# A change to a kernel

A Trainium2 kernel in Tile for eight cores. Each change is traced through the code before it is run; then its result is given, and at the end why.

## The inputs

From the reference program:

~~~python
kernel_name = 'mk_macaron_d1_jaxref_r4_af1aa5'
~~~

The reference program's inputs, by name, type and shape, before any split over the cores:

~~~text
L0_attn_x: bfloat16 [16, 1024, 256]
L0_attn_norm_w: bfloat16 [256]
L0_attn_w_in: bfloat16 [256, 1024]
L0_attn_conv_w: bfloat16 [512, 1, 4]
L0_attn_conv_b: bfloat16 [512]
L0_attn_w_x: bfloat16 [512, 48]
L0_attn_w_dt: bfloat16 [16, 512]
L0_attn_b_dt: bfloat16 [512]
L0_attn_A_log: bfloat16 [512, 16]
L0_attn_D: bfloat16 [512]
L0_attn_w_out: bfloat16 [512, 256]
L0_ffn_w_gate: bfloat16 [704, 256]
L0_ffn_w_up: bfloat16 [704, 256]
L0_ffn_w_down: bfloat16 [256, 704]
~~~

## The kernel

This version passes the check below.

~~~python
from concourse import bass, mybir
F32 = mybir.dt.float32
BF = mybir.dt.bfloat16
U16 = mybir.dt.uint16
I16 = mybir.dt.int16
F16 = mybir.dt.float16
RND = 1.5 * 2.0**32
A = mybir.AluOpType
AF = mybir.ActivationFunctionType
X = mybir.AxisListType.X
G = 4
AHEAD = 1500
CM = (1, 1, 1, 0)
CHUNKS = ((0, 0, 512), (1, 0, 512), (0, 512, 512), (1, 512, 512))
DM = 256
DI = 512
NS = 16
FI = 704
RMS_EPS = 1.1920928955078125e-07
def input_shard_spec():
    return {"L0_attn_x": (("core_a", "core_b", "hbm"), None, None)}
def kernel(tc, ins, outs):
    nc = tc.nc
    v, g_, s, pe = nc.vector, nc.gpsimd, nc.scalar, nc.tensor
    x_in = ins["L0_attn_x"]
    out = outs[0]
    import contextlib
    with contextlib.ExitStack() as st:
        cp = st.enter_context(tc.tile_pool(name="const", bufs=1))
        wp = st.enter_context(tc.tile_pool(name="work", bufs=2))
        ps = st.enter_context(tc.psum_pool(name="ps", bufs=2))
        dr = st.enter_context(tc.tile_pool(name="dr", bufs=2, space=bass.MemoryType.DRAM))
        ident = cp.tile([128, 128], BF, name="ident")
        v.memset(ident[:], 1.0)
        g_.affine_select(out=ident[:], in_=ident[:], compare_op=A.is_equal, fill=0.0, base=0, pattern=[[-1, 128]], channel_multiplier=1)
        mhalf = cp.tile([128, 2, G], F32, name="mhalf")
        v.memset(mhalf[:], -0.5)
        def quant(src, shape3, tag, bufs, ttag=None, stag=None, floor=1e-12, scale_eng=None, norm_eng=None):
            gg, J, B = shape3
            xn = wp.tile([128, gg, J, B], BF, name="xn", tag=tag, bufs=bufs)
            v.tensor_scalar(xn[:].bitcast(U16), src.bitcast(U16), 0x7FFF, None, A.bitwise_and)
            m8 = wp.tile([128, gg, J // 2, B], BF, name="m8", tag=ttag or tag + "t", bufs=4 if ttag else 2)
            v.tensor_tensor(m8[:], xn[:, :, 0:8, :], xn[:, :, 8:16, :], A.max)
            v.tensor_tensor(m8[:, :, 0:4, :], m8[:, :, 0:4, :], m8[:, :, 4:8, :], A.max)
            v.tensor_tensor(m8[:, :, 0:2, :], m8[:, :, 0:2, :], m8[:, :, 2:4, :], A.max)
            sc = wp.tile([128, 3, gg, B], BF, name="sc", tag=stag or tag + "s", bufs=2)
            v.tensor_tensor(sc[:, 0], m8[:, :, 0, :], m8[:, :, 1, :], A.max)
            v.tensor_scalar(sc[:, 1], sc[:, 0], 2.0**14 / 6.0, floor * 2.0**14, A.mult, A.max)
            with nc.allow_low_precision(reason="bf16 scale"):
                v.reciprocal(sc[:, 2], sc[:, 1])
            def bc(t):
                return t.unsqueeze(2).broadcast_to([128, gg, J, B])
            (norm_eng or v).tensor_tensor(xn[:].bitcast(F16), src, bc(sc[:, 2]), A.mult)
            v.tensor_scalar(xn[:].bitcast(I16), xn[:].bitcast(I16), RND, -RND, A.add, A.add)
            (scale_eng or v).tensor_tensor(xn[:], xn[:].bitcast(F16), bc(sc[:, 1]), A.mult)
            return xn
        wgu = cp.tile([128, 2, 2, 16, 44], BF, name="wgu")
        wd = cp.tile([128, 6, 256], BF, name="wd")
        def to_jb(wj, wr, engs):
            for i, e in enumerate(engs):
                o, r_ = wj[:, i, :, :], wr[:, i, :].rearrange("p (b j) -> p j b", j=16)
                (s.copy if e is s else e.tensor_copy)(o, r_)
        raws = {}
        def ffn_load():
            for w, key in enumerate(("L0_ffn_w_gate", "L0_ffn_w_up")):
                wr = wp.tile([128, 6, 256], BF, name="wr", tag="g", bufs=2)
                nc.sync.dma_start(out=wr[:, 0:5, :], in_=ins[key][0:640, :].rearrange("(i p) k -> p i k", p=128))
                nc.sync.dma_start(out=wr[0:64, 5, :], in_=ins[key][640:704, :])
                v.memset(wr[64:128, 5, :], 0.0)
                raws[w] = wr
            wr = wp.tile([128, 2, FI], BF, name="wr2", tag="hb", bufs=2)
            nc.sync.dma_start(out=wr[:], in_=ins["L0_ffn_w_down"][:, :].rearrange("(i p) k -> p i k", p=128))
            raws[2] = wr
        def up_weights(w, engs):
            wj = wp.tile([128, 6, 16, 16], BF, name="wj", tag="ht", bufs=3)
            to_jb(wj, raws[w], engs)
            q = quant(wj[:], (6, 16, 16), "cr", 4, "dg", "qhs")
            qf = q[:].rearrange("p i j b -> p i (j b)")
            for kt in range(2):
                pt = ps.tile([128, 704], BF, name="pt", tag="mm", bufs=2)
                for i in range(6):
                    r = 128 if i < 5 else 64
                    pe.transpose(pt[:, i * 128:i * 128 + r], qf[0:r, i, kt * 128:(kt + 1) * 128], ident[0:r, 0:r])
                s.copy(wgu[:, kt, w].rearrange("k j b -> k b j"), pt[:].rearrange("k (b j) -> k b j", j=16))
        def down_weights():
            wj = wp.tile([128, 2, 16, 44], BF, name="wj2", tag="ht", bufs=3)
            to_jb(wj, raws[2], (s, g_))
            q = quant(wj[:], (2, 16, 44), "cr", 4, "dg", "qhs")
            qf = q[:].rearrange("p i j b -> p i (j b)")
            for i in range(2):
                pt = ps.tile([128, 6, 128], BF, name="pt", tag="bv", bufs=2)
                for f in range(6):
                    r = 128 if f < 5 else 64
                    pe.transpose(pt[0:r, f, :], qf[:, i, f * 128:f * 128 + r], ident[:])
                s.copy(wd[:, 0:5, i * 128:(i + 1) * 128], pt[:, 0:5, :])
                s.copy(wd[0:64, 5, i * 128:(i + 1) * 128], pt[0:64, 5, :])
        state = cp.tile([128, 2, 4, 16], F32, name="state")
        def stats(xt, G, rms=False):
            bs = wp.tile([128, 4, 6], F32, name="bs", tag="bs", bufs=2)
            mv = wp.tile([128, 4, 2], F32, name="mv", tag="mv", bufs=2)
            for g in range(G):
                v.bn_stats(bs[:, g, :], xt[:, g, :])
            for g in range(G):
                v.bn_aggr(mv[:, g, :], bs[:, g, :])
            R = 2 if rms else 1
            rs = wp.tile([128, 2, 4], F32, name="rs", tag="rs", bufs=2)
            nm = wp.tile([128, 2, 4], F32, name="nm", tag="nm", bufs=2)
            v.tensor_scalar(rs[:, 0, 0:G], mv[:, 0:G, 1], 1e-5, None, A.add)
            if rms:
                v.tensor_scalar(rs[:, 1, 0:G], mv[:, 0:G, 1], 1.0 + RMS_EPS, 1e-5 * RMS_EPS, A.mult, A.add)
            g_.tensor_tensor(rs[:, 0:R, 0:G], rs[:, 0:R, 0:G], mhalf[:, 0:R, 0:G], A.pow)
            for r in range(R):
                v.scalar_tensor_tensor(nm[:, r, 0:G], mv[:, 0:G, 0], -1.0, rs[:, r, 0:G], A.mult, A.mult)
            return rs, nm
        def ffn_in(xt, G):
            rs, nm = stats(xt, G)
            xl = wp.tile([128, G, 16, 16], BF, name="xl", tag="xl", bufs=2)
            for g in range(G):
                s.activation(xl[:, g].rearrange("p j b -> p b j"), xt[:, g, :].rearrange("p (b j) -> p b j", j=16), AF.Identity, bias=nm[:, 0, g:g + 1], scale=rs[:, 0, g:g + 1])
            xq = quant(xl[:], (G, 16, 16), "qx", 2)
            xqf = xq[:].rearrange("p g j b -> p g (j b)")
            pt = ps.tile([128, 2, G, 128], BF, name="ptx", tag="tr", bufs=1)
            for k in range(2):
                for g in range(G):
                    pe.transpose(pt[:, k, g, :], xqf[:, g, k * 128:(k + 1) * 128], ident[:])
            xqT = wp.tile([128, 2, G, 128], BF, name="xqT", tag="xqT", bufs=2)
            s.copy(xqT[:], pt[:])
            return xqT
        group_end = []
        def together(acts, first, last):
            if group_end:
                tc.add_manual_dep(first.ins, group_end[-1].ins.name, mybir.DependencyInfo(mybir.DependencyClass.NoSync, mybir.DependencyReason.DATA), reason="groups")
            group_end.append(last)
            for i in acts:
                tc.add_manual_dep(i.ins, last.ins.name, mybir.DependencyInfo(mybir.DependencyClass.Sync, mybir.DependencyReason.DATA), reason="together")
        def ffn_up(xqT, G, alone):
            gu = wp.tile([128, G, 2, 2, 352], BF, name="gu", tag="gu", bufs=1)
            hs = []
            for g in range(G):
                if g % 2 == 0:
                    h = wp.tile([128, 2, 16, 44], BF, name="h", tag="hb", bufs=2)
                    hs.append(h)
                for hh in range(2):
                    pp = ps.tile([128, 2, 512], F32, name="pgu", tag="mm", bufs=2)
                    for w in range(2):
                        for k in range(2):
                            pe.matmul(pp[:, w, 0:352], xqT[:, k, g, :], wgu[:, k, w, hh * 8:hh * 8 + 8, :], start=k == 0, stop=k == 1)
                    if alone:
                        s.activation(gu[:, g, 0, hh], pp[:, 0, 0:352], AF.Silu)
                        v.tensor_tensor(h[:, g % 2, hh * 8:hh * 8 + 8].rearrange("p j b -> p (j b)"), gu[:, g, 0, hh], pp[:, 1, 0:352], A.mult)
                    else:
                        s.copy(gu[:, g, :, hh], pp[:, :, 0:352])
            if not alone:
                gf = gu[:].rearrange("p g w hh c -> p g w (hh c)")
                with tc.high_priority(offset=3 * AHEAD):
                    s.activation(gf[:, :, 0], gf[:, :, 0], AF.Silu)
                for i, h in enumerate(hs):
                    v.tensor_tensor(h[:].rearrange("p g j b -> p g (j b)"), gf[:, 2 * i:2 * i + 2, 0], gf[:, 2 * i:2 * i + 2, 1], A.mult)
            return hs
        def ffn_down(hs, xt, xo, alone, done=None):
            for g2, h in zip(range(0, 2 * len(hs), 2), hs):
                hq = quant(h[:], (2, 16, 44), "qh", 3, scale_eng=v if alone else g_)
                hqf = hq[:].rearrange("p g j b -> p g (j b)")
                po = ps.tile([128, 2, 256], F32, name="po", tag="y" if alone else "mm", bufs=1 if alone else 2)
                for g in range(2):
                    pt = ps.tile([128, 6, 128], BF, name="pth", tag="bv" if alone else "tr", bufs=2 if alone else 1)
                    for f in range(6):
                        r = 128 if f < 5 else 64
                        pe.transpose(pt[0:r, f, :], hqf[:, g, f * 128:f * 128 + r], ident[:])
                    hT = wp.tile([128, 6, 128], BF, name="hT", tag="hT", bufs=2)
                    cpy = v.tensor_copy if alone and g else s.copy
                    cpy(hT[:, 0:5, :], pt[:, 0:5, :])
                    cpy(hT[0:64, 5, :], pt[0:64, 5, :])
                    for f in range(6):
                        r = 128 if f < 5 else 64
                        pe.matmul(po[:, g, :], hT[0:r, f, :], wd[0:r, f, :], start=f == 0, stop=f == 5)
                v.scalar_tensor_tensor(xo[:, g2:g2 + 2, :], po[:], 0.5, xt[:, g2:g2 + 2, :], A.mult, A.add)
                if done is not None:
                    done(g2)
                    done(g2 + 1)
        tails = [cp.tile([128, 2, 3], BF, name=f"tail{i}") for i in range(2)]
        def front(x1, sq, t0, T, first=False):
            G = T // 128
            rs, nm = stats(x1, G, rms=True)
            rs1 = wp.tile([128, 4], F32, name="rs1", tag="rs1", bufs=2)
            v.tensor_scalar(rs1[:, 0:G], rs[:, 0, 0:G], 1.0, None, A.add)
            xn = wp.tile([128, G, 256], BF, name="xnm", tag="xl", bufs=2)
            base = x1
            for g in range(G):
                s.activation(xn[:, g, :], x1[:, g, :], AF.Identity, bias=nm[:, 1, g:g + 1], scale=rs[:, 1, g:g + 1])
            for g in range(G):
                g_.tensor_scalar(base[:, g, :], x1[:, g, :], rs1[:, g:g + 1], nm[:, 0, g:g + 1], A.mult, A.add)
            pt = ps.tile([128, 2, G, 128], BF, name="ptn", tag="tr", bufs=1)
            for k in range(2):
                for g in range(G):
                    pe.transpose(pt[:, k, g, :], xn[:, g, k * 128:(k + 1) * 128], ident[:])
            xnT = wp.tile([128, 2, 3 + T], BF, name="xnT", tag="xnT", bufs=2)
            if t0 == 0:
                g_.memset(xnT[:, :, 0:3], 0.0)
            else:
                g_.tensor_copy(xnT[:, :, 0:3], tails[sq][:])
            s.copy(xnT[:, :, 3:3 + T], pt[:].rearrange("p k g t -> p k (g t)"))
            if t0 + T < 1024:
                g_.tensor_copy(tails[sq][:], xnT[:, :, T:T + 3])
            us, szs, acts, mms = [], [], [], []
            pus = []
            for d2 in range(0, 4, 2):
                pu = ps.tile([128, 2, T], F32, name="pcv", tag="mm", bufs=2)
                for dt in (d2, d2 + 1):
                    for k in range(2):
                        for tap in range(4):
                            mm = pe.matmul(pu[:, dt - d2], wcv[:, k, tap, dt * 128:(dt + 1) * 128], xnT[:, k, tap:tap + T], start=(k == 0 and tap == 0), stop=(k == 1 and tap == 3))
                            mms.append(mm)
                    pus.append(pu[:, dt - d2])
            for dt in range(4):
                u = wp.tile([128, T], BF, name="u", tag="u", bufs=8)
                with tc.high_priority(offset=3 * AHEAD):
                    acts.append(s.activation(u[:], pus[dt], AF.Silu, bias=cbf[:, dt:dt + 1]))
                us.append(u)
            if not first:
                together(acts, mms[0], mms[-1])
            px = ps.tile([48, T], F32, name="px", tag="mm", bufs=2)
            for dt in range(4):
                pe.matmul(px[:], wx[:, dt, :], us[dt][:], start=dt == 0, stop=dt == 3)
            xd = wp.tile([48, T], BF, name="xd", tag="xd", bufs=1)
            s.copy(xd[:], px[:])
            cd = dr.tile([16, T], BF, name="cd", tag="cd", bufs=2)
            nc.sync.dma_start(out=cd[:], in_=xd[32:48, :])
            Cr = []
            for q in range(4):
                cr = wp.tile([128, 4, T], BF, name="cr", tag="cr", bufs=4)
                nc.sync.dma_start(out=cr[:], in_=cd[q * 4:q * 4 + 4, :].unsqueeze(0).broadcast_to([128, 4, T]))
                Cr.append(cr)
            acts, mms = [], []
            pzs = []
            for d2 in range(0, 4, 2):
                pz = ps.tile([128, 2, T], F32, name="pz", tag="mm", bufs=2)
                for dt in (d2, d2 + 1):
                    for k in range(2):
                        mms.append(pe.matmul(pz[:, dt - d2], wz[:, k, dt * 128:(dt + 1) * 128], xnT[:, k, 3:3 + T], start=k == 0, stop=k == 1))
                pzs.append(pz)
            for pz in pzs:
                sz = wp.tile([128, 2, T], BF, name="sz", tag="sz", bufs=4)
                with tc.high_priority(offset=3 * AHEAD):
                    acts.append(s.activation(sz[:], pz[:], AF.Silu))
                szs += [sz[:, 0], sz[:, 1]]
            if not first:
                together(acts, mms[0], mms[-1])
            pb = ps.tile([128, G, 16], F32, name="pb", tag="mm", bufs=2)
            for tt in range(G):
                for dt in range(4):
                    pe.matmul(pb[:, tt, :], us[dt][:, tt * 128:(tt + 1) * 128], wx[:, dt, 16:32], start=dt == 0, stop=dt == 3)
            Bt = wp.tile([128, G, 16], BF, name="Bt", tag="Bt", bufs=2)
            s.copy(Bt[:], pb[:])
            dgs = []
            for q in range(4):
                dg = wp.tile([128, G, 4, 128], BF, name="dg", tag="dg", bufs=4)
                for h in range(0, G, 2):
                    (v if first and q < 2 else g_).tensor_tensor(
                        dg[:, h:h + 2], ident[:].unsqueeze(1).unsqueeze(1).broadcast_to([128, 2, 4, 128]),
                        Bt[:, h:h + 2, q * 4:q * 4 + 4].unsqueeze(3).broadcast_to([128, 2, 4, 128]), A.mult)
                dgs.append(dg)
            dls = []
            vT = wp.tile([128, G, DI], BF, name="vT", tag="vT", bufs=2)
            acts, mms = [], []
            pds = []
            for d2 in range(0, 4, 2):
                pd = ps.tile([128, 2, T], F32, name="pd", tag="mm", bufs=2)
                for dt in (d2, d2 + 1):
                    mms.append(pe.matmul(pd[:, dt - d2], wdt[:, dt * 128:(dt + 1) * 128], xd[0:16, :], start=True, stop=True))
                    pds.append(pd[:, dt - d2])
            for dt in range(4):
                dl = wp.tile([128, T], F32, name="dl", tag="dl", bufs=8)
                with tc.high_priority(offset=3 * AHEAD):
                    acts.append(s.activation(dl[:], pds[dt], AF.Softplus, bias=b2[:, dt:dt + 1]))
                dls.append(dl)
            if not first:
                together(acts, mms[0], mms[-1])
            for dt in range(4):
                vv = wp.tile([128, T], BF, name="vv", tag="vv", bufs=2)
                v.tensor_tensor(vv[:], dls[dt][:], us[dt][:], A.mult)
                pv = ps.tile([128, G, 128], BF, name="pv", tag="tr", bufs=1)
                for tt in range(G):
                    pe.transpose(pv[:, tt, :], vv[:, tt * 128:(tt + 1) * 128], ident[:])
                s.copy(vT[:, :, dt * 128:(dt + 1) * 128], pv[:])
            return dict(us=us, szs=szs, Cr=Cr, dgs=dgs, dls=dls, vT=vT, base=base)
        cm = [0]
        def scan(f, x2, sq, t0, T):
            G = T // 128
            us, szs, Cr, dgs, dls, vT, base = (f[k] for k in ("us", "szs", "Cr", "dgs", "dls", "vT", "base"))
            pend = []
            pys = {}
            def emit_y(after):
                dt, q, gt = pend.pop(0)
                with contextlib.ExitStack() as es:
                    if after is not None:
                        es.enter_context(tc.issue_after(after))
                    if q == 0:
                        pys[dt] = ps.tile([128, T], F32, name="py", tag="y", bufs=1)
                        pe.matmul(pys[dt][:], diagD[:, dt, :], us[dt][:], start=True, stop=False)
                    es.enter_context(tc.high_priority(offset=AHEAD))
                    for i in range(4):
                        pe.matmul(pys[dt][:], ident[:], gt[:, i, :], start=False, stop=(q == 3 and i == 3))
                if q == 3:
                    v.tensor_tensor(szs[dt], szs[dt], pys[dt][:], A.mult)
            for dt in range(4):
                for q in range(4):
                    ht = wp.tile([128, 4, T], BF, name="ht", tag="ht", bufs=3)
                    for i in range(4):
                        n = q * 4 + i
                        dA = wp.tile([128, T], F32, name="dA", tag="dA", bufs=4)
                        s.activation(dA[:], dls[dt][:], AF.Exp, scale=nA[:, dt, n:n + 1])
                        pbv = ps.tile([128, T], F32, name="pbv", tag="bv", bufs=2)
                        with tc.high_priority(offset=AHEAD):
                          for tt in range(G):
                            last = pe.matmul(pbv[:, tt * 128:(tt + 1) * 128], vT[:, tt, dt * 128:(dt + 1) * 128], dgs[q][:, tt, i, :], start=True, stop=True)
                        init = 0.0 if t0 == 0 else state[:, sq, dt, n:n + 1]
                        v.tensor_tensor_scan(ht[:, i, :], dA[:], pbv[:], init, A.mult, A.add)
                        if i == 1 and len(pend) == 2:
                            emit_y(last.ins)
                    if t0 + T < 1024:
                        g_.tensor_copy(state[:, sq, dt, q * 4:q * 4 + 4], ht[:, :, T - 1])
                    gt = wp.tile([128, 4, T], BF, name="gt", tag="g", bufs=2)
                    eng = CM[cm[0] % len(CM)] and g_ or v
                    cm[0] += 1
                    with tc.high_priority(offset=AHEAD if eng is g_ else 0):
                        eng.tensor_tensor(gt[:], ht[:], Cr[q][:], A.mult)
                    pend.append((dt, q, gt))
            while pend:
                emit_y(None)
            for h in range(G // 2):
                po = ps.tile([128, 2, 256], F32, name="pop", tag="mm", bufs=2)
                for i in range(2):
                    tt = h * 2 + i
                    for dt in range(4):
                        pe.matmul(po[:, i, :], szs[dt][:, tt * 128:(tt + 1) * 128], wout[:, dt, :], start=dt == 0, stop=dt == 3)
                v.tensor_tensor(x2[:, h * 2:h * 2 + 2, :], base[:, h * 2:h * 2 + 2, :], po[:], A.add)
        def pre(sq, t0, T, first=False):
            G = T // 128
            xt = wp.tile([128, G, 256], BF, name="xt", tag="xt", bufs=2)
            nc.sync.dma_start(out=xt[:], in_=x_in[sq, t0:t0 + T, :].rearrange("(g p) d -> p g d", p=128))
            x1 = wp.tile([128, G, 256], F32, name="x1", tag="x1", bufs=4)
            if first:
                ffn_load()
                up_weights(0, (s, s, s, s, v, v))
            xqT = ffn_in(xt, G)
            if first:
                up_weights(1, (s, s, s, v, g_, g_))
            hs = ffn_up(xqT, G, first)
            if first:
                down_weights()
            ffn_down(hs, xt, x1, first)
            return x1
        def post(x2, sq, t0, T, last=False):
            G = T // 128
            ot = wp.tile([128, G, 256], BF, name="ot", tag="ot", bufs=1)
            def send(g):
                ov = out[:, t0 + g * 128:t0 + g * 128 + 128, :].rearrange("(r b) p d -> b p r d", b=2)
                ev = wp.tile([128, 8, 256], BF, name="ev", tag="cr" if last else "ev", bufs=4 if last else 1)
                with tc.collective(replica_groups=[list(range(8))], shared_outs=[ev[:]], sems=1) as cc:
                    (recv,) = cc.sems
                    inc = cc.remote_dma_broadcast_einops(ev[:], ot[:, g, :], remote_sem=recv, repeat="R p f -> S p R f")
                    cc.wait_inc(recv, inc, acquire=[ev[:]])
                nc.sync.dma_start(out=ov[sq], in_=ev[:])
            ffn_down(ffn_up(ffn_in(x2, G), G, last), x2, ot, last, send)
        order = CHUNKS
        x1_0 = pre(*order[0], first=True)
        def load(name, shape, src):
            t = cp.tile(shape, BF, name=name)
            nc.sync.dma_start(out=t[:], in_=src)
            return t
        def wload(name, shape, src):
            t = wp.tile(shape, BF, name=name, tag="ht", bufs=3)
            nc.sync.dma_start(out=t[:], in_=src)
            return t
        win = wload("win", [128, 2, 1024], ins["L0_attn_w_in"][:, :].rearrange("(k p) d -> p k d", p=128))
        wout = load("wout", [128, 4, 256], ins["L0_attn_w_out"][:, :].rearrange("(k p) d -> p k d", p=128))
        wx = load("wx", [128, 4, 48], ins["L0_attn_w_x"][:, :].rearrange("(k p) d -> p k d", p=128))
        wdt = load("wdt", [16, 512], ins["L0_attn_w_dt"][:, :])
        alog = load("alog", [128, 4, 16], ins["L0_attn_A_log"][:, :].rearrange("(k p) n -> p k n", p=128))
        nw = load("nw", [128, 2], ins["L0_attn_norm_w"][:].rearrange("(k p) -> p k", p=128))
        cb = load("cb", [128, 4], ins["L0_attn_conv_b"][:].rearrange("(k p) -> p k", p=128))
        bdt = load("bdt", [128, 4], ins["L0_attn_b_dt"][:].rearrange("(k p) -> p k", p=128))
        Dp = load("Dp", [128, 4], ins["L0_attn_D"][:].rearrange("(k p) -> p k", p=128))
        cw = wp.tile([128, 512, 4], BF, name="cw", tag="g", bufs=2)
        nc.sync.dma_start(out=cw[:], in_=ins["L0_attn_conv_w"][:, :, :].rearrange("d o k -> o d k").broadcast_to([128, 512, 4]))
        nwf = cp.tile([128, 2], F32, name="nwf")
        v.tensor_copy(nwf[:], nw[:])
        cbf = cp.tile([128, 4], F32, name="cbf")
        v.tensor_copy(cbf[:], cb[:])
        b2 = cp.tile([128, 4], F32, name="b2")
        v.tensor_scalar(b2[:], bdt[:], 2.0, None, A.mult)
        Df = cp.tile([128, 4], F32, name="Df")
        v.tensor_copy(Df[:], Dp[:])
        nA = cp.tile([128, 4, 16], F32, name="nA")
        s.activation(nA[:], alog[:], AF.Exp)
        v.tensor_scalar(nA[:], nA[:], -1.0, None, A.mult)
        diagD = cp.tile([128, 4, 128], BF, name="diagD")
        for k in range(4):
            v.tensor_scalar(diagD[:, k, :], ident[:], Df[:, k:k + 1], None, A.mult)
        wz = cp.tile([128, 2, 512], BF, name="wz")
        wcv = cp.tile([128, 2, 4, 512], BF, name="wcv")
        for k in range(2):
            v.tensor_scalar(wz[:, k, :], win[:, k, 512:1024], nwf[:, k:k + 1], None, A.mult)
            v.tensor_scalar(win[:, k, 0:512], win[:, k, 0:512], nwf[:, k:k + 1], None, A.mult)
            for tap in range(4):
                g_.tensor_tensor(wcv[:, k, tap, :], win[:, k, 0:512], cw[:, :, tap], A.mult)
        fr = {0: front(x1_0, *order[0], first=True)}
        x1s = {1: pre(*order[1])}
        x2s = {}
        n = len(order)
        for i in range(n):
            if i + 1 < n:
                fr[i + 1] = front(x1s.pop(i + 1), *order[i + 1])
            if i + 2 < n:
                x1s[i + 2] = pre(*order[i + 2])
            if i > 0:
                post(x2s.pop(i - 1), *order[i - 1])
            x2 = fr[i]["base"]
            scan(fr.pop(i), x2, *order[i])
            x2s[i] = x2
        post(x2s.pop(len(order) - 1), *order[-1], last=True)
~~~

## The check

Each version is built for the chip and then run in the instruction-level simulator with its race detector on. The run must end, and the outputs must be finite and agree with the reference within bounds. A version can fail by a data race, a semaphore race, a deadlock, NaN or inf, wrong values, a read of memory that it has not written, or a refusal by the build. The simulator fills memory that was never written with NaN and refuses most reads of bytes that still belong to an earlier tile. Tile gives a tile its slot at its first write; tiles of one tag take their slots in the order in which the code first writes them, while other ready work may be reordered; a deadlock over slots is found when the kernel is built. The race detector takes semaphore waits and drains, with what follows from them, as order. Queue order serves between TensorE's matmuls and transposes, except in the row-tile case below; on another engine it does not order a compute instruction's write after an earlier compute instruction's read, whatever the distance. It also counts as data races, when nothing orders them, two engines on one PSUM bank and 32-partition quadrant, reads included; two matmuls from different row tiles of one tiling mode into one bank and quadrant; and two Pool instructions in which different Q7 cores both read or both write the same 16 partitions, the cores being counted from each operand's start partition. A wait on an engine's compute instruction covers its earlier compute instructions. Most reads of SBUF or PSUM bytes last written under another tensor's name are refused, padding included.

## Change 1, to the kernel above

~~~diff
--- before.py
+++ after.py
@@ -114,11 +114,14 @@
             return rs, nm
         def ffn_in(xt, G):
             rs, nm = stats(xt, G)
+            yield
             xl = wp.tile([128, G, 16, 16], BF, name="xl", tag="xl", bufs=2)
             for g in range(G):
                 s.activation(xl[:, g].rearrange("p j b -> p b j"), xt[:, g, :].rearrange("p (b j) -> p b j", j=16), AF.Identity, bias=nm[:, 0, g:g + 1], scale=rs[:, 0, g:g + 1])
+            yield
             xq = quant(xl[:], (G, 16, 16), "qx", 2)
             xqf = xq[:].rearrange("p g j b -> p g (j b)")
+            yield
             pt = ps.tile([128, 2, G, 128], BF, name="ptx", tag="tr", bufs=1)
             for k in range(2):
                 for g in range(G):
@@ -134,32 +137,40 @@
             for i in acts:
                 tc.add_manual_dep(i.ins, last.ins.name, mybir.DependencyInfo(mybir.DependencyClass.Sync, mybir.DependencyReason.DATA), reason="together")
         def ffn_up(xqT, G, alone):
-            gu = wp.tile([128, G, 2, 2, 352], BF, name="gu", tag="gu", bufs=1)
-            hs = []
+            hs, gus = [], []
             for g in range(G):
                 if g % 2 == 0:
-                    h = wp.tile([128, 2, 16, 44], BF, name="h", tag="hb", bufs=2)
-                    hs.append(h)
+                    gu = wp.tile([128, 2, 2, 2, 352], BF, name="gu", tag="gu", bufs=2)
+                    gus.append(gu)
+                    if alone:
+                        hs.append(wp.tile([128, 2, 16, 44], BF, name="h", tag="hb", bufs=2))
                 for hh in range(2):
                     pp = ps.tile([128, 2, 512], F32, name="pgu", tag="mm", bufs=2)
                     for w in range(2):
                         for k in range(2):
                             pe.matmul(pp[:, w, 0:352], xqT[:, k, g, :], wgu[:, k, w, hh * 8:hh * 8 + 8, :], start=k == 0, stop=k == 1)
                     if alone:
-                        s.activation(gu[:, g, 0, hh], pp[:, 0, 0:352], AF.Silu)
-                        v.tensor_tensor(h[:, g % 2, hh * 8:hh * 8 + 8].rearrange("p j b -> p (j b)"), gu[:, g, 0, hh], pp[:, 1, 0:352], A.mult)
+                        s.activation(gu[:, g % 2, 0, hh], pp[:, 0, 0:352], AF.Silu)
+                        v.tensor_tensor(hs[-1][:, g % 2, hh * 8:hh * 8 + 8].rearrange("p j b -> p (j b)"), gu[:, g % 2, 0, hh], pp[:, 1, 0:352], A.mult)
                     else:
-                        s.copy(gu[:, g, :, hh], pp[:, :, 0:352])
+                        evac = s.copy(gu[:, g % 2, :, hh], pp[:, :, 0:352])
+                yield
             if not alone:
-                gf = gu[:].rearrange("p g w hh c -> p g w (hh c)")
-                with tc.high_priority(offset=3 * AHEAD):
-                    s.activation(gf[:, :, 0], gf[:, :, 0], AF.Silu)
-                for i, h in enumerate(hs):
-                    v.tensor_tensor(h[:].rearrange("p g j b -> p g (j b)"), gf[:, 2 * i:2 * i + 2, 0], gf[:, 2 * i:2 * i + 2, 1], A.mult)
+                gfs = [gu[:].rearrange("p g w hh c -> p g w (hh c)") for gu in gus]
+                for gf in gfs:
+                    with tc.high_priority(offset=3 * AHEAD):
+                        i = s.activation(gf[:, :, 0], gf[:, :, 0], AF.Silu)
+                    tc.add_manual_dep(i.ins, evac.ins.name, mybir.DependencyInfo(mybir.DependencyClass.NoSync, mybir.DependencyReason.DATA), reason="one load")
+                for gf in gfs:
+                    h = wp.tile([128, 2, 16, 44], BF, name="h", tag="hb", bufs=2)
+                    v.tensor_tensor(h[:].rearrange("p g j b -> p g (j b)"), gf[:, :, 0], gf[:, :, 1], A.mult)
+                    hs.append(h)
+                yield
             return hs
         def ffn_down(hs, xt, xo, alone, done=None):
             for g2, h in zip(range(0, 2 * len(hs), 2), hs):
                 hq = quant(h[:], (2, 16, 44), "qh", 3, scale_eng=v if alone else g_)
+                yield
                 hqf = hq[:].rearrange("p g j b -> p g (j b)")
                 po = ps.tile([128, 2, 256], F32, name="po", tag="y" if alone else "mm", bufs=1 if alone else 2)
                 for g in range(2):
@@ -178,10 +189,12 @@
                 if done is not None:
                     done(g2)
                     done(g2 + 1)
+                yield
         tails = [cp.tile([128, 2, 3], BF, name=f"tail{i}") for i in range(2)]
         def front(x1, sq, t0, T, first=False):
             G = T // 128
             rs, nm = stats(x1, G, rms=True)
+            yield
             rs1 = wp.tile([128, 4], F32, name="rs1", tag="rs1", bufs=2)
             v.tensor_scalar(rs1[:, 0:G], rs[:, 0, 0:G], 1.0, None, A.add)
             xn = wp.tile([128, G, 256], BF, name="xnm", tag="xl", bufs=2)
@@ -190,6 +203,7 @@
                 s.activation(xn[:, g, :], x1[:, g, :], AF.Identity, bias=nm[:, 1, g:g + 1], scale=rs[:, 1, g:g + 1])
             for g in range(G):
                 g_.tensor_scalar(base[:, g, :], x1[:, g, :], rs1[:, g:g + 1], nm[:, 0, g:g + 1], A.mult, A.add)
+            yield
             pt = ps.tile([128, 2, G, 128], BF, name="ptn", tag="tr", bufs=1)
             for k in range(2):
                 for g in range(G):
@@ -202,6 +216,7 @@
             s.copy(xnT[:, :, 3:3 + T], pt[:].rearrange("p k g t -> p k (g t)"))
             if t0 + T < 1024:
                 g_.tensor_copy(tails[sq][:], xnT[:, :, T:T + 3])
+            yield
             us, szs, acts, mms = [], [], [], []
             pus = []
             for d2 in range(0, 4, 2):
@@ -219,6 +234,7 @@
                 us.append(u)
             if not first:
                 together(acts, mms[0], mms[-1])
+            yield
             px = ps.tile([48, T], F32, name="px", tag="mm", bufs=2)
             for dt in range(4):
                 pe.matmul(px[:], wx[:, dt, :], us[dt][:], start=dt == 0, stop=dt == 3)
@@ -232,6 +248,7 @@
                 nc.sync.dma_start(out=cr[:], in_=cd[q * 4:q * 4 + 4, :].unsqueeze(0).broadcast_to([128, 4, T]))
                 Cr.append(cr)
             acts, mms = [], []
+            yield
             pzs = []
             for d2 in range(0, 4, 2):
                 pz = ps.tile([128, 2, T], F32, name="pz", tag="mm", bufs=2)
@@ -263,6 +280,7 @@
             dls = []
             vT = wp.tile([128, G, DI], BF, name="vT", tag="vT", bufs=2)
             acts, mms = [], []
+            yield
             pds = []
             for d2 in range(0, 4, 2):
                 pd = ps.tile([128, 2, T], F32, name="pd", tag="mm", bufs=2)
@@ -277,6 +295,7 @@
             if not first:
                 together(acts, mms[0], mms[-1])
             for dt in range(4):
+                yield
                 vv = wp.tile([128, T], BF, name="vv", tag="vv", bufs=2)
                 v.tensor_tensor(vv[:], dls[dt][:], us[dt][:], A.mult)
                 pv = ps.tile([128, G, 128], BF, name="pv", tag="tr", bufs=1)
@@ -329,7 +348,7 @@
             while pend:
                 emit_y(None)
             for h in range(G // 2):
-                po = ps.tile([128, 2, 256], F32, name="pop", tag="mm", bufs=2)
+                po = ps.tile([128, 2, 256], F32, name="pop", tag="y", bufs=1)
                 for i in range(2):
                     tt = h * 2 + i
                     for dt in range(4):
@@ -343,13 +362,13 @@
             if first:
                 ffn_load()
                 up_weights(0, (s, s, s, s, v, v))
-            xqT = ffn_in(xt, G)
+            xqT = yield from ffn_in(xt, G)
             if first:
                 up_weights(1, (s, s, s, v, g_, g_))
-            hs = ffn_up(xqT, G, first)
+            hs = yield from ffn_up(xqT, G, first)
             if first:
                 down_weights()
-            ffn_down(hs, xt, x1, first)
+            yield from ffn_down(hs, xt, x1, first)
             return x1
         def post(x2, sq, t0, T, last=False):
             G = T // 128
@@ -362,9 +381,21 @@
                     inc = cc.remote_dma_broadcast_einops(ev[:], ot[:, g, :], remote_sem=recv, repeat="R p f -> S p R f")
                     cc.wait_inc(recv, inc, acquire=[ev[:]])
                 nc.sync.dma_start(out=ov[sq], in_=ev[:])
-            ffn_down(ffn_up(ffn_in(x2, G), G, last), x2, ot, last, send)
+            xqT = yield from ffn_in(x2, G)
+            hs = yield from ffn_up(xqT, G, last)
+            yield from ffn_down(hs, x2, ot, last, send)
+        def weave(*gens):
+            res, live = [None] * len(gens), dict(enumerate(gens))
+            while live:
+                for i, gen in list(live.items()):
+                    try:
+                        next(gen)
+                    except StopIteration as e:
+                        res[i] = e.value
+                        del live[i]
+            return res
         order = CHUNKS
-        x1_0 = pre(*order[0], first=True)
+        (x1_0,) = weave(pre(*order[0], first=True))
         def load(name, shape, src):
             t = cp.tile(shape, BF, name=name)
             nc.sync.dma_start(out=t[:], in_=src)
@@ -405,18 +436,21 @@
             v.tensor_scalar(win[:, k, 0:512], win[:, k, 0:512], nwf[:, k:k + 1], None, A.mult)
             for tap in range(4):
                 g_.tensor_tensor(wcv[:, k, tap, :], win[:, k, 0:512], cw[:, :, tap], A.mult)
-        fr = {0: front(x1_0, *order[0], first=True)}
-        x1s = {1: pre(*order[1])}
+        fr = dict(enumerate(weave(front(x1_0, *order[0], first=True))))
+        x1s = dict(enumerate(weave(pre(*order[1])), 1))
         x2s = {}
         n = len(order)
         for i in range(n):
+            todo = []
             if i + 1 < n:
-                fr[i + 1] = front(x1s.pop(i + 1), *order[i + 1])
+                todo.append((fr, i + 1, front(x1s.pop(i + 1), *order[i + 1])))
+            if i > 0:
+                todo.append((x2s, None, post(x2s.pop(i - 1), *order[i - 1])))
             if i + 2 < n:
-                x1s[i + 2] = pre(*order[i + 2])
-            if i > 0:
-                post(x2s.pop(i - 1), *order[i - 1])
+                todo.append((x1s, i + 2, pre(*order[i + 2])))
+            for (where, key, _), r in zip(todo, weave(*(t[2] for t in todo))):
+                where[key] = r
             x2 = fr[i]["base"]
             scan(fr.pop(i), x2, *order[i])
             x2s[i] = x2
-        post(x2s.pop(len(order) - 1), *order[-1], last=True)
+        weave(post(x2s.pop(n - 1), *order[-1], last=True))
~~~

### Trace

1. The hunks in order.
 - `ffn_in` gains three `yield`s: after `stats` (tags rs, nm), after xl (tag xl) and after `quant` (tag qx). It becomes a generator.
 - `ffn_up`: one gu of [128, 4, 2, 2, 352], bufs=1, becomes one [128, 2, 2, 2, 352] per pair of g, tag gu, bufs=2. There is a `yield` after each g. The non-alone h (tag hb) is now created after the Silus. Each Silu gets a NoSync dependency on `evac`, the last copy.
 - `ffn_down`: yields after `quant` and after each pair.
 - `front`: yields between its stages and at the top of each dt trip.
 - `scan`: `pop` moves from PSUM tag mm (2) to tag y (1).
 - `pre` and `post` use `yield from`; `weave` runs generators round-robin.
 - Main loop: front(i+1), post(i-1) and pre(i+2) are woven in that order, where they formerly ran front, pre, post one after the other.

2. Python mechanics. Do the generators return the right things? `weave` stores `e.value`, so `front` yields its dict, `pre` its x1, and `post` None into `x2s[None]`, which nobody pops. `dict(enumerate(weave(pre(*order[1])), 1))` gives key 1. The arguments `x1s.pop(i + 1)` and `x2s.pop(i - 1)` are evaluated when the generator is created, and those keys exist by then. No `with` block spans a `yield`, so no priority context leaks. Closed.

3. Space. Before, gu was 4·2·2·352·2 = 11264 bytes per partition in one slot. After, it is 2·2·2·352·2 = 5632 bytes in two slots, again 11264. `pop` is 2·256·4 = 2048 bytes, one bank, the same as py [128, 512] F32 in tag y. The pools do not grow.

4. `pop` on tag y. Is py still held when `pop` is first written? `while pend: emit_y(None)` runs every remaining py before it. Each py's last reader, `v.tensor_tensor(szs[dt], szs[dt], pys[dt][:], A.mult)`, is written before `pop`. The second `pop` waits only on the add into x2 of the first. Closed.

5. PSUM tags tr and mm under weaving. Does any such tile span a `yield`?
 - ptx, ptn, pv and pth are each transposed into and copied out within one segment.
 - The pcv, pz and pd pairs, and px and pb, are consumed before the next `yield`. The `yield` in the dt loop comes after the Softplus has read every pd.
 - pgu is evacuated before the `yield` that ends its g.
 - Non-alone po and its `v.scalar_tensor_tensor` are in one segment.
 None spans one. The `together` groups are still chained in code order through `group_end`.

6. SBUF tags held across yields: rs, nm and xl with bufs=2 and three users in one round.
 - Round 1 at i=1 writes rs for front, post, pre. The pre one waits for the front rs or the post rs to be released; the front one's release takes front's round 2 work: xnm, rs1 and the base `g_.tensor_scalar`.
 - xnm is first in xl's order for that round, so it does not stand behind pre's xl.
 - Pre's xl waits for xnm's transposes or for post's `quant`, whichever frees a slot first. The transposes need tag tr, where ptn of front precedes the ptx tiles.
 Front is first on each tag, so this wait resolves. Closed.

7. Tag gu in a lone `ffn_up`. At i=0 the woven pair is front(1) and pre(2), so only pre(2) uses gu. g=0 first writes gu0 and g=2 first writes gu1. Two slots hold both; evac at g=3, hh=1 runs, the Silus follow, and the h multiplies release both slots. Pre(1), which runs alone, is the same. The first and last chunks have `alone` set and the added dependency is not made. These are sound.

8. Tag gu with two users. At i=1 the list is front(2), post(0), pre(3), and neither `ffn_up` is alone (`last=False`, `first=False`). Do post and pre keep step? Both yield after stats, after xl and after quant. Then both run ptx, xqT and g=0 in round 4. So they are in lockstep:
 - round 4: post gu0, then pre gu0, first written at `s.copy(gu[:, g % 2, :, hh], pp[:, :, 0:352])`;
 - round 5: g=1, same tiles;
 - round 6: g=2, post gu1, then pre gu1.
 Tag gu has 2 slots, and first writes are in code order, so post gu0 and pre gu0 take both. Post gu1 needs one of them released.

9. What releases post gu0? Its accessors are the copies for g=0 and 1, the Silu `s.activation(gf[:, :, 0], gf[:, :, 0], AF.Silu)` and the multiply into h. The Silu carries `tc.add_manual_dep(i.ins, evac.ins.name, ...)`. Which way does that edge point? In `together` the same call makes each activation come after `last`, the matmul; the reverse would oppose the data dependency on that matmul's output. So the Silu comes after `evac`. `evac` is the last value assigned: g=3, hh=1, a write into post gu1.

10. The cycle is then: first write of post gu1 → waits for a slot → post gu0's release → its Silu → after post's `evac` → a write to post gu1, which has no slot. Could pre gu0 give the slot instead? Its Silu waits for pre's own `evac`, into pre gu1, which stands behind post gu1 on the tag. Neither slot is ever freed.

11. Can reordering avoid it? NoSync means no semaphore, but the edge still orders the two on the ScalarE stream for the scheduler. `high_priority` on the Silu cannot lift it over its dependency. Without that edge the gu0 Silu would need only its own copies and could run early; the edge alone closes the loop. The front woven alongside does not use gu.

12. Remaining places. Tag hb (2): in round 8 (after g=3 in round 7) post writes two h and pre two more; post's first is released by the first `quant` in its `ffn_down`, which needs nothing from pre's h, and pre's first h can then take its slot. Tag xqT (2) holds one for post and one for pre. In qh (3), post's and pre's hq alternate, each read by its own transposes. No second fault appears.

13. Weighing. The gu cycle is met at the first loop trip with both post and pre, on every schedule, since slot order follows the code and the dependency is fixed. No space or operand refusal was found that would come before it. Forecast: a deadlock over the slots of tag gu, found when the kernel is built, with the first write of post(0)'s second gu waiting for ever.

Verdict before the run: it deadlocks (chance of passing: 4 in 100).

### Result

The version deadlocked.

~~~text
concourse.bass_interp.DeadlockException: Deadlock detected!
Tile pgu_2233 (needed by I-2234, InstMatmult from kernel.py::151) is waiting for a slot of tag 'mm' of pool 'ps' (bufs=2); all of that tag's slots are held by pgu_2220, pgu_2226.
Tile gu_2219 (needed by I-2225, InstTensorCopy from kernel.py::156) is waiting for a slot of tag 'gu' (without tag= or offset=, a tile's tag is its name) of pool 'work' (bufs=2); all of that tag's slots are held by gu_2095, gu_2119.
If the tiles on a line above must be live at the same time, raise bufs= for their tag or give some of them another tag.
Core 0, ins I-2235, InstMatmult from kernel.py::151 deadlocked waiting for instruction I-2234, InstMatmult from kernel.py::151 to start in instruction I-2235
Core 0, ins I-2236, InstMatmult from kernel.py::151 deadlocked waiting for instruction I-2235, InstMatmult from kernel.py::151 to start in instruction I-2236
Core 0, ins I-2238, InstTensorCopy from kernel.py::156 deadlocked waiting for instruction I-2235, InstMatmult from kernel.py::151 to complete in instruction I-2238
Core 0, ins I-2238, InstTensorCopy from kernel.py::156 deadlocked waiting for instruction I-2237, InstMatmult from kernel.py::151 to complete in instruction I-2238
Core 0, ins I-2238, InstTensorCopy from kernel.py::156 deadlocked waiting for instruction I-2225, InstTensorCopy from kernel.py::156 to start in instruction I-2238
Core 0, ins I-2241, InstMatmult from kernel.py::151 deadlocked waiting for instruction I-2240, InstMatmult fro
~~~

## Trying a fix

Steps 8 to 10 found this: gu_2095 and gu_2119 are likely post's and pre's first pair, gu_2219 post's second, needed by copy I-2225. The `yield` after each g alternates them; `gu` must be taken post, post, pre, pre.

~~~diff
--- before.py
+++ after.py
@@ -155,5 +155,4 @@
                     else:
                         evac = s.copy(gu[:, g % 2, :, hh], pp[:, :, 0:352])
-                yield
             if not alone:
                 gfs = [gu[:].rearrange("p g w hh c -> p g w (hh c)") for gu in gus]
~~~

Without that `yield`, post writes both its `gu` tiles and evacuates every `pgu` before pre starts; its Silus and multiplies then release both slots. Space is unchanged; two more `gu` slots would add 11264 bytes to about 209376, over 208 KiB. Pre's `h` tiles wait on `hb` for post's later `quant`, which needs nothing from pre that is blocked. A fault hidden in the other woven stages is the remaining risk. Chance of passing: 83 in 100.

The patched version passed the check.

The run confirms that writing one generator's pair before the other's removes the deadlock; it tested no hunk alone and was not on a chip. The patch cures the fault and gives up weaving other stages between the `g` trips. "`gu` must be taken post, post, pre, pre" is too narrow: pre's pair first would also avoid the alternation. No other printed place needs mending.

## Why change 1 failed

A tile held across a `yield` may depend, for its release, on a later tile of the same tag only if that later tile can still get a slot. This follows from first writes taking slots in code order. Before the change, one `gu` held all four groups in one slot, and each `ffn_up` was written whole before the next.

On a chip. The build stops while the instructions are being ordered, so no program exists and nothing reaches a chip.

The trace in hindsight. The forecast was right, and steps 8 to 10 decided it. The message's slot line agrees; the `mm` line is the same jam one stage earlier, which the trace did not predict.

Step 9 inferred the direction of the manual edge from `together`. The slot line bears it out: `gu_2219`, created just before `pgu_2220`, is post's second tile, and it could have got a slot if post's first Silu did not wait for `evac`.

Step 7 is loose in "The first and last chunks have `alone` set". Only the first chunk's `pre` and the last chunk's `post` do; `post` of chunk 0 and `pre` of chunk 3 take the other branch, as step 8 uses.

Step 6 counts the base `g_.tensor_scalar` among the work that frees front's `rs`. That instruction reads `rs1` and `nm`, so it holds `nm`; `rs` is freed by the `nm`, `rs1` and `xnm` instructions. The wait still resolves.

Step 11's "the edge alone closes the loop" claims too much. Without the edge, post's second `gu` would get a slot, but pre's second would not: pre's first is freed by a multiply into pre's first `h`, which stands behind post's second `h` on `hb`. That one needs post's g=3, whose `pgu` tiles stand behind pre's g=2 tiles on `mm`, and those wait for pre's second `gu`. This is a count from the code; no run tested it.

The space sum of 11264 bytes before and after recounts correctly. The patched version's pass agrees with steps 4 to 7, that the lines it keeps hide no other failure.

To carry over. When generators that share a pool tag are interleaved, count the tiles each holds across every `yield`, and check whether releasing a held tile depends, directly or through waits on other tags, on an instruction that must first get another slot of the same tag when none can come free.
